# A change to a kernel

A Trainium2 kernel in raw Bass. Each change is traced through the code before it is run; then its result is given, and at the end why.

## The inputs

From the reference program:

~~~python
kernel_name = 'mk_decoder_postln_d1_seqx_r8_44c269'
~~~

The reference program's inputs, by name, type and shape:

~~~text
x: float32 [32, 64, 256]
ctx_512: float32 [32, 64, 64]
L0_attn_Wq: float32 [192, 256]
L0_attn_Wk: float32 [192, 256]
L0_attn_Wv: float32 [384, 256]
L0_attn_Wa: float32 [6, 256]
L0_attn_Wb: float32 [6, 256]
L0_attn_A_log: float32 [6]
L0_attn_dt_bias: float32 [6]
L0_attn_conv_q_w: float32 [192, 1, 4]
L0_attn_conv_k_w: float32 [192, 1, 4]
L0_attn_conv_v_w: float32 [384, 1, 4]
L0_attn_Wg: float32 [384, 256]
L0_attn_norm_w: float32 [64]
L0_attn_Wo: float32 [256, 384]
L0_xattn_q_norm_w: float32 [256]
L0_xattn_k_norm_w: float32 [64]
L0_xattn_w_out: float32 [256, 256]
L0_ffn_wa: float32 [256, 16]
L0_ffn_rg: float32 [16, 256, 128]
L0_ffn_rgb: float32 [16, 128]
L0_ffn_rw1: float32 [16, 256, 128]
L0_ffn_rb1: float32 [16, 128]
L0_ffn_rw2: float32 [16, 128, 256]
L0_ffn_rb2: float32 [16, 256]
L0_ffn_sg: float32 [2, 256, 128]
L0_ffn_sgb: float32 [2, 128]
L0_ffn_sw1: float32 [2, 256, 128]
L0_ffn_sb1: float32 [2, 128]
L0_ffn_sw2: float32 [2, 128, 256]
L0_ffn_sb2: float32 [2, 256]
~~~

## The kernel

This version passes the check below. Parts that the changes do not touch are left out, as marked.

~~~python
from contextlib import ExitStack
import numpy as np
import concourse.bass as bass
from concourse import mybir
F32 = mybir.dt.float32
BF16 = mybir.dt.bfloat16
U32 = mybir.dt.uint32
ALU = mybir.AluOpType
ACT = mybir.ActivationFunctionType
AXX = mybir.AxisListType.X
B, T, D = 32, 64, 256
NTOK = B * T
P = 128
NT = NTOK // P
KD = D // P
H, DK, DV = 6, 32, 64
HH = H // 2
KR = HH * DK
HV = H * DV
KSZ = 4
GT = 512
NG = NTOK // GT
SPG = GT // P
# ... lines 24 to 28 left out
NGATE = HV + 2 * H
NH, NKV, HD = 16, 4, 16
# ... lines 31 to 36 stand in the diff
C_ID = 0
# ... lines 38 to 44 left out
C_VM = C_KM + 8
# ... lines 46 to 52 stand in the diff
    f = np.arange(P)[None, :]
    t = np.arange(T)[None, :]
# ... lines 55 to 64 left out
    inv = (1.0 / np.float32(10000.0) ** (np.arange(0, HD, 2, dtype=np.float32) / np.float32(HD))).astype(np.float32)
    fr = np.outer(np.arange(T, dtype=np.float32), inv)
    emb = np.concatenate([fr, fr], -1)
    sign = np.where(np.arange(HD) < HD // 2, -1.0, 1.0)
# ... lines 69 to 74 stand in the diff
R_QN = R_DT + H
R_KN = R_QN + D
NROW = R_KN + CKV
W_TAP = 0
W_NORM = W_TAP + NCH * KSZ
W_GB = W_NORM + 1
W_B1 = W_GB + NE
NCOL = W_B1 + NE
def at(count):
    return count + HEAD
def alone(eng):
    eng.nop(nofuse=True)
def over(ap, axis, n):
    ap = ap.unsqueeze(axis)
# ... lines 89 to 95 stand in the diff
        engine_sems = {"pe": [], "act": [], "dve": [], "pool": []}
        def counted(engine, name):
            s = ctx.enter_context(nc.semaphore(name))
            engine_sems[engine].append(s)
            return s
        def dma_sem(name):
            return ctx.enter_context(nc.semaphore(name))
        def start_counts(eng, name):
            for s in engine_sems[name]:
# ... lines 105 to 127 stand in the diff
        small = sb("small", 8 * NT * H)
        work = sb("work", 12 * 1024)
        ident = consts[:, C_ID:C_ID + P]
        tmask = consts[:, C_TM:C_TM + T]
        ps = ctx.enter_context(nc.psum_tensor("ps", [P, 8, 512], F32))
        x3 = xn[:].rearrange("p (n d) -> p n d", d=D)
        xT3 = xT[:].rearrange("p (k n) -> p k n", k=KD)
        wc3 = wc[:].rearrange("p (k c) -> p k c", k=KD)
# ... lines 136 to 142 left out
        T_G, T_C, T_NK, T_RQ, T_A, T_B = range(6)
# ... lines 144 to 155 stand in the diff
        s_out = [dma_sem(f"out_done{u}") for u in range(2)]
        s_unit_in = [dma_sem(f"unit_in{u}") for u in range(2)]
        s_idb = counted("dve", "bf16_masks_ready")
# ... lines 159 to 244 left out
        s_w0 = counted("pe", "block_solves_ready")
# ... lines 246 to 251 left out
        s_og = counted("dve", "gated_ready")
# ... lines 253 to 263 left out
        s_rsd = counted("dve", "layernorm_scale_ready")
# ... lines 265 to 318 left out
        s_x2c = counted("dve", "second_layernorm_rows_kept")
        s_bn2 = counted("dve", "second_layernorm_stats_step")
        s_rqa = counted("act", "query_scale_act_step")
        s_rqd = counted("dve", "query_scale_ready")
# ... lines 323 to 351 stand in the diff
        s_lg = counted("pe", "router_logits_ready")
        s_el = counted("act", "router_exponentials_ready")
        s_rt = counted("dve", "routing_step")
# ... lines 355 to 358 left out
        s_acc0 = counted("dve", "outputs_started")
        s_h = counted("pe", "hidden_ready")
        s_ge = counted("act", "gate_branch_ready")
        s_yy = counted("dve", "hidden_product_ready")
        s_eo = counted("pe", "expert_output_ready")
        s_eot = counted("pe", "expert_output_tile_ready")
        s_ac = counted("dve", "expert_output_added")
        s_bn3 = counted("dve", "last_layernorm_stats_step")
# ... lines 367 to 377 stand in the diff
            sp.dma_start(consts[:], consts_d).then_inc(s_cst, 16)
            sp.dma_start(colp[:], col_d).then_inc(s_cst, 16)
# ... lines 380 to 386 stand in the diff
            sp.dma_start(wo3, wo_d.rearrange("(k p) c -> p k c", k=3)).then_inc(s_wo, 16)
# ... lines 388 to 394 stand in the diff
                    sp.wait_ge(s_rs, at(n + 1))
# ... lines 396 to 430 left out
            with sp.Fori(0, NT // 2) as i:
                for u in range(2):
# ... lines 433 to 435 left out
                    for z in range(2):
# ... lines 437 to 451 stand in the diff
                    sp.wait_ge(s_ob, at(n + 1))
# ... lines 453 to 464 stand in the diff
                pe.wait_ge(s_xs, at(g + 1))
                alone(pe)
                for m in range(SPG):
                    pe.wait_ge(s_gev, at(SPG * g + m - 1))
# ... lines 469 to 505 left out
                for m in range(SPG):
                    mm = pe.transpose(ps[:, 6, m * P:(m + 1) * P], ssb[:, m * P:(m + 1) * P], ident)
                mm.then_inc(s_sst, 1)
# ... lines 509 to 515 stand in the diff
                    n = 2 * i + u
# ... lines 517 to 519 left out
                    pe.matmul(ps[:, u, 0:H * T], consts[:, C_LTRI:C_LTRI + P],
# ... lines 521 to 603 left out
            with pe.Fori(0, NT // 2) as i:
# ... lines 605 to 653 left out
                for u in range(2):
                    n = 2 * i + u
                    pe.wait_ge(s_ove, at(n + 1))
                    alone(pe)
# ... lines 658 to 664 stand in the diff
                    pe.wait_ge(s_x2, at(n + 1))
# ... lines 666 to 671 left out
                for u in range(2):
# ... lines 673 to 676 left out
                    for k in range(KD):
# ... lines 678 to 683 stand in the diff
                    pe.wait_ge(s_cs, at(n + 1))
                    pe.wait_ge(s_cte, at(n - 1))
                    alone(pe)
                    pe.transpose(ps[0:NE, u, 0:P], combs[:, u, :], ident).then_inc(s_ct, 1)
                for u in range(2):
                    n = 2 * i + u
                    pe.wait_ge(s_cte, at(n + 1))
                    pe.wait_ge(s_acc0, at(n - 1))
# ... lines 692 to 726 stand in the diff
            act.wait_ge(s_cst, 48)
            with act.Fori(0, NG) as g:
# ... lines 729 to 813 left out
            with act.Fori(0, NT // 2) as i:
# ... lines 815 to 827 left out
                for u in range(2):
                    n = 2 * i + u
                    for f in range(2):
                        act.wait_ge(s_pt, at(2 * n + f + 1))
                        act.wait_ge(s_pv, at(n - 1))
                        act.activation(probT[:, u, f, :], ps[:, 6 + f, :], ACT.Copy).then_inc(s_pte, 1)
                for u in range(2):
# ... lines 835 to 837 left out
                    act.activation(oT[:, u].rearrange("p f n -> p (f n)"), ps[:, u, 0:D], ACT.Copy).then_inc(s_ove, 1)
            act.wait_ge(s_mv2, at(NT))
            act.activation(sd2, mv2[:, :, 1], ACT.Sqrt, bias=eps).then_inc(s_ln2a, 1)
            with act.Fori(0, NT // 2) as i:
                for u in range(2):
# ... lines 843 to 846 left out
                    act.activation(x2Ts[:, u], src, ACT.Copy)
                    act.activation(x2T3[:, :, bass.ds(n * P, P)], src, ACT.Copy).then_inc(s_x2e, 1)
                for u in range(2):
                    n = 2 * i + u
# ... lines 851 to 871 stand in the diff
                    act.wait_ge(s_bn3, at(2 * n + 2))
                    act.wait_ge(s_ri3, at(n - 1))
                    act.activation(sd3[:, u, :], mv3[:, u, 1:2], ACT.Sqrt, bias=eps).then_inc(s_sd3, 1)
        @block.vector
# ... lines 876 to 883 stand in the diff
                    r = ROWS[j]
# ... lines 885 to 924 left out
            with dve.Fori(0, NT // 2) as i:
                for u in range(2):
                    n = 2 * i + u
                    dve.wait_ge(s_kmm, at(n - 1))
                    for f in range(2):
                        ins = dve.tensor_tensor(blk[0:KR, u, f, 1], over(arena[0:KR, bass.ds(n * P + f * NTOK, P)], 1, HH),
# ... lines 931 to 933 left out
                    dve.tensor_tensor(est[:, u], est[:, u], over(small[:, bass.ds(n * H + T_C * NT * H, H)], 2, T),
                                      ALU.mult).then_inc(s_ec, 1)
# ... lines 936 to 940 left out
                    dve.tensor_tensor(rst[:, u].rearrange("p (f h) t -> p f (h t)", f=2), prod[:, :, 0], e2,
# ... lines 942 to 948 stand in the diff
            dve.wait_ge(s_kd, at(1))
            dve.tensor_reduce(rk, ksq.rearrange("p (n c) -> p n c", c=CKV), AXX, ALU.add).then_inc(s_kd, 1)
# ... lines 951 to 953 left out
            dve.tensor_tensor(ctx3, ctx3, over(rk, 2, CKV), ALU.mult).then_inc(s_kd, 1)
            dve.wait_ge(s_blk_in, 16 * 12)
# ... lines 956 to 962 stand in the diff
                    dve.wait_ge(s_z, at(n + 1))
                    dve.tensor_tensor(wsol[:, u, :], wsol[:, u, :], ps[:, 4 + u, 0:HV], ALU.subtract).then_inc(s_w2, 1)
                for u in range(2):
# ... lines 966 to 969 left out
                    dve.tensor_tensor(og[:, u, :], ps[:, 6 + u, 0:HV], sgr[:, u, :], ALU.mult).then_inc(s_og, 1)
                for u in range(2):
# ... lines 972 to 974 left out
                    dve.tensor_reduce(ms[:, u, :], osq[:, u, :].rearrange("p (h t) -> p h t", h=H), AXX,
                                      ALU.add).then_inc(s_ms, 1)
# ... lines 977 to 1005 left out
            with dve.Fori(0, NT // 2) as i:
# ... lines 1007 to 1026 left out
                for u in range(2):
# ... lines 1028 to 1030 left out
                    row = xn[:, bass.ds(n * D, D)]
# ... lines 1032 to 1044 left out
            with dve.Fori(0, NT // 2) as i:
                for u in range(2):
                    n = 2 * i + u
                    row = xn[:, bass.ds(n * D, D)]
                    dve.wait_ge(s_x2t, at(n - 1))
                    dve.wait_ge(s_x2c, at(n - 1))
                    dve.tensor_scalar(x2s[:, u, :], row, mv2_flat[:, bass.ds(2 * n, 1)], sd2[:, bass.ds(n, 1)],
                                      ALU.subtract, ALU.mult).then_inc(s_x2, 1)
                    dve.wait_ge(s_x2, at(n + 1))
                    alone(dve)
                    dve.tensor_copy(row, x2s[:, u, :]).then_inc(s_x2c, 1)
            steps = [0]
            def routed(ins):
                ins.then_inc(s_rt, 1)
                steps[0] += 1
                dve.wait_ge(s_rt, at(steps[0]))
# ... lines 1061 to 1065 left out
            for k, sel in enumerate((pick, pick2)):
                routed(dve.tensor_reduce(best[:, k], left, AXX, ALU.max))
                routed(dve.tensor_tensor(lower, left, over(best[:, k], 2, E), ALU.is_lt))
                routed(dve.scalar_tensor_tensor(lower, lower, 64.0, iota, ALU.mult, ALU.add))
                routed(dve.tensor_reduce(best[:, 2], lower, AXX, ALU.min))
                routed(dve.tensor_tensor(sel, iota, over(best[:, 2], 2, E), ALU.is_equal))
# ... lines 1072 to 1117 stand in the diff
                    row = xn[:, bass.ds(n * D, D)]
                    dve.wait_ge(s_ob, at(n - 1))
                    alone(dve)
                    dve.bn_stats(bn3[:, u, :], row).then_inc(s_bn3, 1)
                    dve.wait_ge(s_bn3, at(2 * n + 1))
                    alone(dve)
                    dve.bn_aggr(mv3[:, u, :], bn3[:, u, :]).then_inc(s_bn3, 1)
                for u in range(2):
                    n = 2 * i + u
                    row = xn[:, bass.ds(n * D, D)]
                    dve.wait_ge(s_sd3, at(n + 1))
                    dve.reciprocal(ri3[:, u, :], sd3[:, u, :]).then_inc(s_ri3, 1)
                    dve.wait_ge(s_ri3, at(n + 1))
                    dve.wait_ge(s_out[u], 16 * i + 16)
                    dve.tensor_scalar(ob[:, u, :], row, mv3[:, u, 0:1], ri3[:, u, :],
                                      ALU.subtract, ALU.mult).then_inc(s_ob, 1)
        @block.gpsimd
        def _(pool):
# ... lines 1136 to 1151 left out
            with pool.Fori(0, NT // 2) as i:
                for u in range(2):
# ... lines 1154 to 1158 left out
                    for f in range(2):
                        ins = pool.tensor_tensor(blk[0:KR, u, f, 0],
# ... lines 1161 to 1207 left out
            with pool.Fori(0, NT // 2) as i:
                for u in range(2):
# ... lines 1210 to 1215 left out
                    row = xn[:, bass.ds(n * D, D)]
                    pool.tensor_tensor(qt1[:, u, :], row, rope_q[0], ALU.mult)
                    for z in range(2):
                        ins = pool.tensor_tensor(qt2[:, u, :].rearrange(halves, h=NH, z=2)[:, :, z],
# ... lines 1220 to 1223 left out
                    pool.tensor_tensor(qr[:, u, :], qt1[:, u, :], qt2[:, u, :], ALU.add).then_inc(s_qr, 1)
                    pool.wait_ge(s_vin[u], 32 * (i + 1))
                    pool.wait_ge(s_pv, at(n - 1))
                    for s in range(2):
                        ins = pool.tensor_tensor(vblk[:, u, s].rearrange("p g (z c) -> p g z c", z=2),
# ... lines 1229 to 1232 left out
                for u in range(2):
# ... lines 1234 to 1236 left out
                    for f in range(2):
# ... lines 1238 to 1249 stand in the diff
    from concourse.bass_utils import run_bass_kernel_spmd as _run
    a = {k: _np.asarray(v) for k, v in inputs.items()}
    x = _np.ascontiguousarray(a["x"]).reshape(NTOK, D)
    wq, wk, wv = a["L0_attn_Wq"], a["L0_attn_Wk"], a["L0_attn_Wv"]
    cat = _np.concatenate
# ... lines 1255 to 1259 left out
    col[:, W_GB:W_GB + NE] = cat([a["L0_ffn_rgb"], a["L0_ffn_sgb"]]).T
    col[:, W_B1:W_B1 + NE] = cat([a["L0_ffn_rb1"], a["L0_ffn_sb1"]]).T
    row = cat([a["L0_attn_A_log"], a["L0_attn_dt_bias"], a["L0_xattn_q_norm_w"], a["L0_xattn_k_norm_w"]])
# ... lines 1263 to 1275 stand in the diff
    for name in arrays:
        arrays[name] = _np.ascontiguousarray(arrays[name], dtype=_np.float32)
        args.append(nc.dram_tensor(name + "_dram", arrays[name].shape, F32, kind="ExternalInput").ap())
    out = nc.dram_tensor("out_dram", (NTOK, D), F32, kind="ExternalOutput").ap()
# ... lines 1280 to 1282 left out
~~~

## The check

Each version is built for the chip and then run in the instruction-level simulator with its race detector on. The run must end, and the outputs must be finite and agree with the reference within bounds. A version can fail by a data race, a semaphore race, a deadlock, NaN or inf, wrong values, a read of memory that it has not written, or a refusal by the build. The simulator fills memory that was never written with NaN and refuses most reads of bytes that still belong to an earlier tile. The race detector takes semaphore waits and drains, with what follows from them, as order. Queue order serves between TensorE's matmuls and transposes, except in the row-tile case below; on another engine it does not order a compute instruction's write after an earlier compute instruction's read, whatever the distance. It also counts as data races, when nothing orders them, two engines on one PSUM bank and 32-partition quadrant, reads included; two matmuls from different row tiles of one tiling mode into one bank and quadrant; and two Pool instructions in which different Q7 cores both read or both write the same 16 partitions, the cores being counted from each operand's start partition. A wait on an engine's compute instruction covers its earlier compute instructions. Most reads of SBUF or PSUM bytes last written under another tensor's name are refused, padding included.

## Change 1, to the kernel above

~~~diff
--- before.py
+++ after.py
@@ -31,6 +31,8 @@
 CKV = NKV * HD
 E, SH, F = 16, 2, 128
 NE = E + SH
+NSLOT = 48
+EW = 2 * KD * F + D
 BL = 32
 HEAD = 16
 NEG = -1e30
@@ -46,7 +48,11 @@
 C_COS = C_VM + 32
 C_SIN = C_COS + HD
 C_IOTA = C_SIN + HD
-NCONST = C_IOTA + NE
+C_K128 = C_IOTA + NE
+C_TILE = C_K128 + NT
+C_PRE = C_TILE + NSLOT
+C_ONE = C_PRE + P
+NCONST = C_ONE + P
 def constants():
     c = np.zeros((P, NCONST), np.float32)
     p = np.arange(P)[:, None]
@@ -69,6 +75,10 @@
     c[:, C_COS:C_COS + HD] = np.tile(np.cos(emb), (2, 1))
     c[:, C_SIN:C_SIN + HD] = np.tile(np.sin(emb) * sign, (2, 1))
     c[:, C_IOTA:C_IOTA + NE] = np.arange(NE)[None, :]
+    c[:, C_K128:C_K128 + NT] = P * np.arange(NT)[None, :]
+    c[:, C_TILE:C_TILE + NSLOT] = np.arange(NSLOT)[None, :]
+    c[:, C_PRE:C_PRE + P] = p < f
+    c[:, C_ONE:C_ONE + P] = 1.0
     return c
 R_ALOG = 0
 R_DT = R_ALOG + H
@@ -89,7 +99,7 @@
     shape = list(ap.shape)
     shape[axis] = n
     return ap.to_broadcast(shape)
-def build(nc, xt_d, x_d, ctx_d, consts_d, row_d, col_d, wc_d, wg_d, wo_d, wout_d, wa_d, wexp_d, b2_d, out_d):
+def build(nc, xt_d, x_d, ctx_d, consts_d, row_d, col_d, wc_d, wg_d, wo_d, wout_d, wa_d, wexp_d, b2_d, bias_d, out_d):
     with ExitStack() as ctx:
         def sb(name, cols, dt=F32):
             return ctx.enter_context(nc.sbuf_tensor(name, [P, cols], dt))
@@ -105,23 +115,33 @@
                 eng.sem_inc(s, HEAD)
         scores_dr = nc.dram_tensor("scores_dr", [NT, P, H * T], F32, kind="Internal").ap()
         attend_dr = nc.dram_tensor("attend_dr", [NT, P, H * T], F32, kind="Internal").ap()
+        bias_dr = nc.dram_tensor("bias_dr", [3, E * 2 * F], BF16, kind="Internal").ap()
+        slots_dr = nc.dram_tensor("slots_dr", [(NSLOT + 4) * P, D], F32, kind="Internal").ap()
+        expert_dr = nc.dram_tensor("expert_dr", [NSLOT * P, D], F32, kind="Internal").ap()
         inverse_dr = nc.dram_tensor("inverse_dr", [2, 2, B, HH * BL * BL], F32, kind="Internal").ap()
+        BPC = E * 2 * F // P
         consts = sb("consts", NCONST)
         rowp = sb("rowp", NROW)
         colp = sb("colp", NCOL)
         idb = sb("idb", P, BF16)
+        onesb = sb("onesb", P, BF16)
         negb = sb("negb", 2 * T, BF16)
         xT = sb("xT", KD * NTOK)
         xn = sb("xn", NT * D)
         arena = sb("arena", 4 * NTOK)
-        vt = sb("vt", NT * HV)
-        sg = sb("sg", NT * HV)
+        vsg = sb("vsg", 2 * NT * HV)
+        vt = vsg[:, 0:NT * HV]
+        sg = vsg[:, NT * HV:2 * NT * HV]
         ab = sb("ab", NT * 2 * H)
         wc = sb("wc", KD * NCHAN)
         wg = sb("wg", KD * NGATE)
         wo = sb("wo", 3 * D)
         wout = sb("wout", KD * D)
         ctxn = sb("ctxn", NT * CKV)
+        zero = sb("zero", D)
+        brow = sb("brow", E * 2 * F, BF16)
+        bsp = sb("bsp", 3 * BPC)
+        bsb = sb("bsb", 3 * BPC, BF16)
         krope = sb("krope", NT * CKV)
         ropes = sb("ropes", 2 * D + 2 * CKV)
         n2 = sb("n2", NT * 2 * H)
@@ -144,12 +164,10 @@
         stats = small[:, 6 * NT * H:7 * NT * H]
         rq_tab = small[:, 7 * NT * H:7 * NT * H + NT]
         s_cst = dma_sem("constants_in")
-        s_wc = dma_sem("conv_weights_in")
-        s_wg = dma_sem("gate_weights_in")
+        s_wg = dma_sem("projection_weights_in")
         s_wo = dma_sem("out_weights_in")
         s_xt = [dma_sem(f"xt_in{g}") for g in range(NG)]
-        s_xn = dma_sem("x_in")
-        s_ctx = dma_sem("context_in")
+        s_xn = dma_sem("x_and_context_in")
         s_sc_out = [dma_sem(f"scores_out{u}") for u in range(2)]
         s_blk_in = dma_sem("blocks_in")
         s_inv_out = dma_sem("inverse_out")
@@ -323,29 +341,69 @@
         s_ln2a = counted("act", "second_layernorm_deviation_ready")
         s_ln2d = counted("dve", "second_layernorm_scale_ready")
         x2T3 = xT3
-        wbuf = vt[:, 0:2 * 768].rearrange("p (u c) -> p u c", u=2)
-        hbuf = vt[:, 1536:1536 + 2 * GT].rearrange("p (u c) -> p u c", u=2)
-        ybf = vt[:, 2560:2560 + 2 * GT].rearrange("p (u c) -> p u c", u=2)
-        x2s = vt[:, 3584:3584 + 2 * D].rearrange("p (u c) -> p u c", u=2)
-        x2Ts = vt[:, 4096:4096 + 2 * D].rearrange("p (u k n) -> p u k n", u=2, k=KD)
+        wres = vsg
+        wsh = work[:, 7768:7768 + SH * EW].rearrange("p (u c) -> p u c", u=SH)
+        hbuf = arena[:, 0:2 * GT].rearrange("p (u c) -> p u c", u=2)
+        ybf = arena[:, 1024:1024 + 2 * GT].rearrange("p (u c) -> p u c", u=2)
+        x2s = arena[:, 2048:2048 + 2 * D].rearrange("p (u c) -> p u c", u=2)
+        x2Ts = arena[:, 2560:2560 + 2 * D].rearrange("p (u k n) -> p u k n", u=2, k=KD)
         wab = sb("wab", KD * E)
         b2s = sb("b2s", D)
         def route(k):
-            return sg[:, k * NT * E:(k + 1) * NT * E].rearrange("p (n e) -> p n e", e=E)
-        elog, aff, lower, pick, pick2, spare = (route(k) for k in range(6))
-        elog_flat = sg[:, 0:NT * E]
-        comb_flat = sg[:, 2048:2048 + NT * NE]
-        best = sg[:, 6 * NT * E:6 * NT * E + 8 * NT].rearrange("p (k n) -> p k n", k=8)
-        comb = sg[:, 2048:2048 + NT * NE].rearrange("p (n e) -> p n e", e=NE)
-        combs = sg[:, 2400:2400 + 2 * NE].rearrange("p (u e) -> p u e", u=2)
-        combT = sg[:, 2448:2448 + 2 * P].rearrange("p (u n) -> p u n", u=2)
-        ob = sg[:, 2816:2816 + 2 * D].rearrange("p (u c) -> p u c", u=2)
-        bn3 = sg[:, 3328:3340].rearrange("p (u c) -> p u c", u=2)
-        mv3 = sg[:, 3340:3344].rearrange("p (u c) -> p u c", u=2)
-        sd3 = sg[:, 3344:3346].rearrange("p (u c) -> p u c", u=2)
-        ri3 = sg[:, 3346:3348].rearrange("p (u c) -> p u c", u=2)
+            return arena[:, 3072 + k * NT * E:3072 + (k + 1) * NT * E].rearrange("p (n e) -> p n e", e=E)
+        elog, aff, lower, pick, pick2, spare, chosen, cum, cum2, slot = (route(k) for k in range(10))
+        elog_flat = arena[:, 3072:3072 + NT * E]
+        best = arena[:, 5632:5632 + 8 * NT].rearrange("p (k n) -> p k n", k=8)
+        w_flat = arena[:, 5632 + 5 * NT:5632 + 7 * NT]
+        byexp = arena[:, 5760:5760 + 8 * E].rearrange("p (k e) -> p k e", k=8)
+        comb_flat = arena[:, 5888:5888 + NT * NE]
+        comb = comb_flat.rearrange("p (n e) -> p n e", e=NE)
+        combs = arena[:, 6176:6176 + 2 * NE].rearrange("p (u e) -> p u e", u=2)
+        combT = arena[:, 6212:6212 + 2 * P].rearrange("p (u n) -> p u n", u=2)
+        by_tile = arena[:, 6468:6468 + NSLOT * E].rearrange("p (j e) -> p j e", e=E)
+        expert_f = arena[:, 7236:7236 + NSLOT]
+        bn3 = arena[:, 7284:7296].rearrange("p (u c) -> p u c", u=2)
+        mv3 = arena[:, 7296:7300].rearrange("p (u c) -> p u c", u=2)
+        sd3 = arena[:, 7300:7302].rearrange("p (u c) -> p u c", u=2)
+        ri3 = arena[:, 7302:7304].rearrange("p (u c) -> p u c", u=2)
+        ob = arena[:, 7304:7304 + 2 * D].rearrange("p (u c) -> p u c", u=2)
+        slots_i = sb("slots_i", 2 * NT, U32)
+        idxs = sb("idxs", 2 * 8, U32)
+        expert_i = sb("expert_i", NSLOT, U32)
+        W4 = 4
+        xg = work[:, 0:W4 * D].rearrange("p (v c) -> p v c", v=W4)
+        xgT = work[:, 1024:1024 + W4 * D].rearrange("p (v k n) -> p v k n", v=W4, k=KD)
+        geb = work[:, 2048:2048 + W4 * F].rearrange("p (v c) -> p v c", v=W4)
+        yhb = work[:, 2560:2560 + W4 * F].rearrange("p (v c) -> p v c", v=W4)
+        yTb = work[:, 3072:3072 + W4 * F].rearrange("p (v c) -> p v c", v=W4)
+        yob = work[:, 3584:3584 + W4 * D].rearrange("p (v c) -> p v c", v=W4)
+        xst = work[:, 9304:9304 + 2 * 4 * D].rearrange("p (b c) -> p b c", b=2)
+        got = vsg[:, 0:2 * 8 * D].rearrange("p (b k c) -> p b k c", b=2, k=8)
+        s_zero_in = dma_sem("slots_cleared")
+        s_brow = dma_sem("biases_in_then_parts_out_then_rows_in")
+        s_wr = dma_sem("routed_weights_in")
+        s_scat = [dma_sem(f"rows_scattered{b}") for b in range(2)]
+        s_xg = [dma_sem(f"slot_rows_in{v}") for v in range(W4)]
+        s_yout = [dma_sem(f"slot_rows_out{v}") for v in range(W4)]
+        s_got = [dma_sem(f"expert_rows_in{b}") for b in range(2)]
+        s_bs = counted("dve", "bias_parts_ready")
+        s_mask = counted("dve", "chosen_experts_ready")
+        s_pre = counted("pe", "prefix_counts_ready")
+        s_comb = counted("dve", "combine_weights_ready")
+        s_slots = counted("dve", "slots_ready")
+        s_xst = counted("act", "rows_staged")
+        s_ix = counted("pool", "slot_numbers_staged")
+        s_xgt = counted("pe", "slot_rows_turned")
+        s_xge = counted("act", "slot_rows_turned_in_sbuf")
+        s_hh = counted("pe", "slot_hidden_ready")
+        s_gg = counted("act", "slot_gate_ready")
+        s_yh = counted("dve", "slot_product_ready")
+        s_yt = counted("pe", "slot_product_turned")
+        s_yte = counted("dve", "slot_product_turned_in_sbuf")
+        s_yo = counted("pe", "slot_output_ready")
+        s_yoe = counted("act", "slot_output_in_sbuf")
+        s_f1 = counted("dve", "expert_rows_added")
         s_rw = dma_sem("router_weights_in")
-        s_we = [dma_sem(f"expert_weights_in{u}") for u in range(2)]
         s_x2 = counted("dve", "second_layernorm_done")
         s_x2t = counted("pe", "tokens_turned")
         s_x2e = counted("act", "tokens_turned_in_sbuf")
@@ -367,11 +425,12 @@
         s_sd3 = counted("act", "last_layernorm_deviation_ready")
         s_ri3 = counted("dve", "last_layernorm_scale_ready")
         s_ob = counted("dve", "output_rows_ready")
-        ROUTE_STEPS = 21
         UIN = 1 + 2 + 8
         block = ctx.enter_context(nc.Block())
         @block.sync
         def _(sp):
+            for v in range(W4):
+                sp.sem_inc(s_yout[v], 16)
             for u in range(2):
                 sp.sem_inc(s_out[u], 16)
                 sp.sem_inc(s_sc_out[u], 16)
@@ -380,7 +439,7 @@
             sp.dma_start(rowp[:], row_d.partition_broadcast(P)).then_inc(s_cst, 16)
             sp.dma_start(xT3[:, :, 0:GT], xt_d.rearrange("(k p) n -> p k n", k=KD)[:, :, 0:GT]).then_inc(s_xt[0], 16)
             sp.dma_start(wg3, wg_d.rearrange("(k p) c -> p k c", k=KD)).then_inc(s_wg, 16)
-            sp.dma_start(wc3, wc_d.rearrange("(k p) c -> p k c", k=KD)).then_inc(s_wc, 16)
+            sp.dma_start(wc3, wc_d.rearrange("(k p) c -> p k c", k=KD)).then_inc(s_wg, 16)
             for g in range(1, NG):
                 sp.dma_start(xT3[:, :, g * GT:(g + 1) * GT],
                              xt_d.rearrange("(k p) n -> p k n", k=KD)[:, :, g * GT:(g + 1) * GT]).then_inc(s_xt[g], 16)
@@ -388,7 +447,15 @@
             sp.dma_start(wout3, wout_d.rearrange("(k p) c -> p k c", k=KD)).then_inc(s_wo, 16)
             sp.dma_start(x3, x_d.rearrange("(n p) d -> p n d", p=P)).then_inc(s_xn, 16)
             sp.dma_start(ctxn[:].rearrange("p (n c) -> p n c", c=CKV),
-                         ctx_d.rearrange("(n p) c -> p n c", p=P)).then_inc(s_ctx, 16)
+                         ctx_d.rearrange("(n p) c -> p n c", p=P)).then_inc(s_xn, 16)
+            sp.dma_start(bsp[:, 0:BPC], bias_d).then_inc(s_brow, 16)
+            sp.wait_ge(s_bs, at(1))
+            for j in range(NSLOT + 4):
+                sp.dma_start(slots_dr[j * P:(j + 1) * P], zero[:]).then_inc(s_zero_in, 16)
+            sp.wait_ge(s_bs, at(6))
+            sp.dma_start(bias_dr.rearrange("k (p c) -> p k c", p=P), bsb[:].rearrange("p (k c) -> p k c", k=3)).then_inc(s_brow, 16)
+            sp.wait_ge(s_brow, 32)
+            sp.dma_start(brow[0:3, :], bias_dr).then_inc(s_brow, 16)
             with sp.Fori(0, NT // 2) as i:
                 for u in range(2):
                     n = 2 * i + u
@@ -437,15 +504,28 @@
                         sp.dma_start(vdup[64 * z:64 * z + 64, u],
                                      ctx_d.rearrange("(n s k) c -> n k s c", s=2, k=T)[bass.ds(n, 1)]
                                      .rearrange("n k s c -> (n k) s c")).then_inc(s_vin[u], 16)
-            sp.wait_ge(s_w0, at(NT))
+            sp.wait_ge(s_og, at(NT))
+            sp.wait_ge(s_rsd, at(NT))
+            for e in range(0, E, 4):
+                sp.dma_start(wres[:, e * EW:(e + 4) * EW].rearrange("p (e c) -> p e c", e=4),
+                             wexp_d[e:e + 4].rearrange("e p c -> p e c")).then_inc(s_wr, 16)
+            sp.dma_start(wsh, wexp_d[E:NE].rearrange("e p c -> p e c")).then_inc(s_rw, 16)
             sp.dma_start(wab[:].rearrange("p (k e) -> p k e", k=KD),
                          wa_d.rearrange("(k p) e -> p k e", k=KD)).then_inc(s_rw, 16)
             sp.dma_start(b2s[0:NE, :], b2_d).then_inc(s_rw, 16)
-            with sp.Fori(0, NE // 2) as i:
-                for u in range(2):
-                    e = 2 * i + u
-                    sp.wait_ge(s_eo, at(4 * (e - 1)))
-                    sp.dma_start(wbuf[:, u, :], wexp_d[bass.ds(e, 1)].rearrange("e p c -> p (e c)")).then_inc(s_we[u], 16)
+            for b in range(2):
+                sp.wait_ge(s_scat[b], 16 * NT)
+            for v in range(W4):
+                sp.dma_start(xg[:, v, :], slots_dr[v * P:(v + 1) * P]).then_inc(s_xg[v], 16)
+            with sp.Fori(0, NSLOT // W4) as i:
+                for v in range(W4):
+                    j = W4 * i + v
+                    sp.wait_ge(s_xgt, at(j + 1))
+                    sp.dma_start(xg[:, v, :], slots_dr[bass.ds((j + W4) * P, P)]).then_inc(s_xg[v], 16)
+                for v in range(W4):
+                    j = W4 * i + v
+                    sp.wait_ge(s_yoe, at(j + 1))
+                    sp.dma_start(expert_dr[bass.ds(j * P, P)], yob[:, v, :]).then_inc(s_yout[v], 16)
             with sp.Fori(0, NT // 2) as i:
                 for u in range(2):
                     n = 2 * i + u
@@ -453,12 +533,13 @@
                     sp.dma_start(out_d[bass.ds(n * P, P)], ob[:, u, :]).then_inc(s_out[u], 16)
             for u in range(2):
                 sp.wait_ge(s_out[u], 16 * (NT // 2) + 16)
+            for v in range(W4):
+                sp.wait_ge(s_xg[v], 16 * (NSLOT // W4 + 1))
         @block.tensor
         def _(pe):
             start_counts(pe, "pe")
             pe.wait_ge(s_cst, 48)
-            pe.wait_ge(s_wg, 16)
-            pe.wait_ge(s_wc, 16)
+            pe.wait_ge(s_wg, 32)
             for g in range(NG):
                 pe.wait_ge(s_xt[g], 16)
             with pe.Fori(0, NG) as g:
@@ -509,7 +590,7 @@
             pe.wait_ge(s_n2, at(NG))
             pe.wait_ge(s_gev, at(NT))
             pe.wait_ge(s_conv, at(NCH * NG))
-            pe.wait_ge(s_idb, at(2))
+            pe.wait_ge(s_idb, at(3))
             alone(pe)
             with pe.Fori(0, NT // 2) as i:
                 for u in range(2):
@@ -658,7 +739,7 @@
                     for k in range(KD):
                         mm = pe.matmul(ps[:, u, D:2 * D], oT[:, u, k, :], wout3[:, k, :], start=(k == 0), stop=(k == KD - 1))
                     mm.then_inc(s_xp, 1)
-            pe.wait_ge(s_rw, 32)
+            pe.wait_ge(s_rw, 48)
             with pe.Fori(0, NT // 2) as i:
                 for u in range(2):
                     n = 2 * i + u
@@ -678,6 +759,11 @@
                         mm = pe.matmul(ps[:, 2 + u, 0:E], x2Ts[:, u, k, :], wab[:, k * E:(k + 1) * E],
                                        start=(k == 0), stop=(k == KD - 1))
                     mm.then_inc(s_lg, 1)
+            pe.wait_ge(s_mask, at(1))
+            pe.matmul(ps[:, 6, 0:NT * E], consts[:, C_PRE:C_PRE + P], chosen.rearrange("p n e -> p (n e)"),
+                      start=True, stop=True)
+            pe.matmul(ps[:, 7, 0:NT * E], consts[:, C_ONE:C_ONE + P], chosen.rearrange("p n e -> p (n e)"),
+                      start=True, stop=True).then_inc(s_pre, 1)
             with pe.Fori(0, NT // 2) as i:
                 for u in range(2):
                     n = 2 * i + u
@@ -692,35 +778,71 @@
                     alone(pe)
                     pe.matmul(ps[:, 2 + u, 0:D], combT[0:NE, u, :], b2s[0:NE, :], start=True, stop=True).then_inc(s_b2, 1)
             pe.wait_ge(s_acc0, at(NT))
-            alone(pe)
-            with pe.Fori(0, NE // 2) as i:
-                for k in range(2 * NG + 1):
-                    if k < 2 * NG:
-                        u, g = divmod(k, NG)
-                        m = 2 * NG * i + k
-                        if g == 0:
-                            pe.wait_ge(s_we[u], 16 * (i + 1))
-                        pe.wait_ge(s_yy, at(m - 1))
-                        alone(pe)
+            def shared_expert(u):
+                for g in range(NG + 1):
+                    m = NG * u + g
+                    if g < NG:
+                        if m >= 2:
+                            pe.wait_ge(s_yy, at(m - 1))
                         for w in range(2):
                             for c in range(KD):
                                 o = w * KD * F + c * F
-                                mm = pe.matmul(ps[:, 2 * w + k % 2, :], wbuf[:, u, o:o + F], x2T3[:, c, g * GT:(g + 1) * GT],
+                                mm = pe.matmul(ps[:, 2 * w + g % 2, :], wsh[:, u, o:o + F], x2T3[:, c, g * GT:(g + 1) * GT],
                                                start=(c == 0), stop=(c == KD - 1))
                         mm.then_inc(s_h, 1)
-                    if k > 0:
-                        u, g = divmod(k - 1, NG)
-                        m = 2 * NG * i + k - 1
+                    if g > 0:
+                        m = NG * u + g - 1
                         pe.wait_ge(s_yy, at(m + 1))
-                        alone(pe)
                         for t in range(SPG):
-                            pe.wait_ge(s_ac, at(SPG * (m - 1) + t + 1))
-                            alone(pe)
-                            mm = pe.matmul(ps[:, 4 + t, 0:D], ybf[:, (k - 1) % 2, t * P:(t + 1) * P],
-                                           wbuf[:, u, 2 * KD * F:2 * KD * F + D], start=True, stop=True)
+                            if m > 0:
+                                pe.wait_ge(s_ac, at(SPG * (m - 1) + t + 1))
+                            mm = pe.matmul(ps[:, 4 + t, 0:D], ybf[:, (g - 1) % 2, t * P:(t + 1) * P],
+                                           wsh[:, u, 2 * KD * F:EW], start=True, stop=True)
                             if t < SPG - 1:
                                 mm.then_inc(s_eot, 1)
                         mm.then_inc(s_eo, 1)
+            shared_expert(0)
+            pe.wait_ge(s_ac, at(NT))
+            pe.wait_ge(s_yy, at(NG))
+            pe.wait_ge(s_wr, 64)
+            pe.wait_ge(s_brow, 48)
+            pe.wait_ge(s_slots, at(1))
+            with pe.Fori(0, NSLOT // W4) as i:
+                for v in range(W4):
+                    j = W4 * i + v
+                    pe.wait_ge(s_xg[v], 16 * (i + 1))
+                    pe.wait_ge(s_yte, at(j - W4 + 1))
+                    alone(pe)
+                    for k in range(KD):
+                        mm = pe.transpose(ps[:, 2 * v, k * P:(k + 1) * P], xg[:, v, k * P:(k + 1) * P], ident)
+                    mm.then_inc(s_xgt, 1)
+                which = []
+                for v in range(W4):
+                    j = W4 * i + v
+                    e = pe.value_load(expert_i[0:1, bass.ds(j, 1)], min_val=0, max_val=E - 1)
+                    which.append(e)
+                    pe.wait_ge(s_xge, at(j + 1))
+                    pe.wait_ge(s_yoe, at(j - W4 + 1))
+                    alone(pe)
+                    h = ps[:, 2 * v + 1, 0:2 * F]
+                    pe.matmul(h, onesb[0:3, :], brow[0:3, bass.ds(e * (2 * F), 2 * F)], start=True, stop=False)
+                    for k in range(KD):
+                        mm = pe.matmul(h, xgT[:, v, k, :],
+                                       wres[:, bass.ds(e * EW + k * 2 * F, 2 * F)], start=False, stop=(k == KD - 1))
+                    mm.then_inc(s_hh, 1)
+                for v in range(W4):
+                    j = W4 * i + v
+                    pe.wait_ge(s_yh, at(j + 1))
+                    alone(pe)
+                    pe.transpose(ps[:, 2 * v, 2 * P:3 * P], yhb[:, v, :], ident).then_inc(s_yt, 1)
+                for v in range(W4):
+                    j = W4 * i + v
+                    pe.wait_ge(s_yte, at(j + 1))
+                    alone(pe)
+                    pe.matmul(ps[:, 2 * v + 1, D:2 * D], yTb[:, v, :], wres[:, bass.ds(which[v] * EW + 2 * KD * F, D)],
+                              start=True, stop=True).then_inc(s_yo, 1)
+            pe.wait_ge(s_yoe, at(NSLOT))
+            shared_expert(1)
         @block.scalar
         def _(act):
             start_counts(act, "act")
@@ -851,21 +973,44 @@
                     act.wait_ge(s_lg, at(n + 1))
                     alone(act)
                     act.activation(elog_flat[:, bass.ds(n * E, E)], ps[:, 2 + u, 0:E], ACT.Exp, scale=-1.0).then_inc(s_el, 1)
+            act.wait_ge(s_x2c, at(NT))
+            with act.Fori(0, NT // 8) as i:
+                for b in range(2):
+                    act.wait_ge(s_scat[b], 128 * i)
+                    alone(act)
+                    act.activation(xst[:, b, :], xn[:, bass.ds((2 * i + b) * 4 * D, 4 * D)], ACT.Copy).then_inc(s_xst, 1)
             with act.Fori(0, NT // 2) as i:
                 for u in range(2):
                     n = 2 * i + u
                     act.wait_ge(s_ct, at(n + 1))
                     act.wait_ge(s_b2, at(n - 1))
                     act.activation(combT[0:NE, u, :], ps[0:NE, u, 0:P], ACT.Copy).then_inc(s_cte, 1)
-            with act.Fori(0, NE // 2) as i:
-                for k in range(2 * NG):
-                    m = 2 * NG * i + k
-                    e = 2 * i + k // NG
+            def shared_expert(u):
+                for g in range(NG):
+                    m = NG * u + g
                     act.wait_ge(s_h, at(m + 1))
-                    act.wait_ge(s_yy, at(m - 1))
-                    alone(act)
-                    act.activation(hbuf[:, k % 2, :], ps[:, k % 2, :], ACT.Gelu,
-                                   bias=colp[:, bass.ds(e + W_GB, 1)]).then_inc(s_ge, 1)
+                    if m >= 2:
+                        act.wait_ge(s_yy, at(m - 1))
+                    act.activation(hbuf[:, g % 2, :], ps[:, g % 2, :], ACT.Gelu,
+                                   bias=colp[:, E + u + W_GB:E + u + W_GB + 1]).then_inc(s_ge, 1)
+            shared_expert(0)
+            with act.Fori(0, NSLOT // W4) as i:
+                for v in range(W4):
+                    j = W4 * i + v
+                    act.wait_ge(s_xgt, at(j + 1))
+                    act.wait_ge(s_hh, at(j - W4 + 1))
+                    act.activation(xgT[:, v].rearrange("p k n -> p (k n)"), ps[:, 2 * v, 0:D], ACT.Copy).then_inc(s_xge, 1)
+                for v in range(W4):
+                    j = W4 * i + v
+                    act.wait_ge(s_hh, at(j + 1))
+                    act.wait_ge(s_yh, at(j - W4 + 1))
+                    act.activation(geb[:, v, :], ps[:, 2 * v + 1, 0:F], ACT.Gelu).then_inc(s_gg, 1)
+                for v in range(W4):
+                    j = W4 * i + v
+                    act.wait_ge(s_yo, at(j + 1))
+                    act.wait_ge(s_yout[v], 16 * i + 16)
+                    act.activation(yob[:, v, :], ps[:, 2 * v + 1, D:2 * D], ACT.Copy).then_inc(s_yoe, 1)
+            shared_expert(1)
             with act.Fori(0, NT // 2) as i:
                 for u in range(2):
                     n = 2 * i + u
@@ -876,8 +1021,18 @@
         def _(dve):
             start_counts(dve, "dve")
             dve.wait_ge(s_cst, 48)
+            dve.memset(zero[:], 0.0).then_inc(s_bs, 1)
+            dve.memset(onesb[:], 1.0).then_inc(s_idb, 1)
             dve.tensor_copy(idb[:], ident).then_inc(s_idb, 1)
             dve.tensor_copy(negb[:], consts[:, C_NEG:C_NEG + 2 * T]).then_inc(s_idb, 1)
+            dve.wait_ge(s_brow, 16)
+            for k in range(3):
+                if k > 0:
+                    dve.wait_ge(s_bs, at(2 * k))
+                    dve.tensor_tensor(bsp[:, k * BPC:(k + 1) * BPC], bsp[:, (k - 1) * BPC:k * BPC],
+                                      bsb[:, (k - 1) * BPC:k * BPC], ALU.subtract).then_inc(s_bs, 1)
+                    dve.wait_ge(s_bs, at(2 * k + 1))
+                dve.tensor_copy(bsb[:, k * BPC:(k + 1) * BPC], bsp[:, k * BPC:(k + 1) * BPC]).then_inc(s_bs, 1)
             with dve.Fori(0, NG) as g:
                 for j in range(NCH):
                     m = NCH * g + j
@@ -942,7 +1097,7 @@
                                       ALU.mult).then_inc(s_rs, 1)
                     dve.tensor_tensor(ast[:, u].rearrange("p (f h) t -> p f (h t)", f=2), prod[:, :, 1], e2,
                                       ALU.mult).then_inc(s_as, 1)
-            dve.wait_ge(s_ctx, 16)
+            dve.wait_ge(s_xn, 32)
             dve.memset(eps, 1e-5).then_inc(s_zero, 1)
             dve.memset(eps16, HD * 1e-5).then_inc(s_zero, 1)
             dve.tensor_tensor(ksq, ctxn[:], ctxn[:], ALU.mult).then_inc(s_kd, 1)
@@ -956,7 +1111,7 @@
             invert(dve, s_invd, 0, 2, tmp_d)
             dve.wait_ge(s_as, at(NT))
             dve.memset(ps[:, 4:6, :], 0.0).then_inc(s_zero, 1)
-            dve.wait_ge(s_xn, 16)
+            dve.wait_ge(s_xn, 32)
             with dve.Fori(0, NT // 2) as i:
                 for u in range(2):
                     n = 2 * i + u
@@ -1072,46 +1227,99 @@
                 if k == 0:
                     routed(dve.scalar_tensor_tensor(spare, sel, -4.0, left, ALU.mult, ALU.add))
                     left = spare
+            dve.tensor_tensor(chosen, pick, pick2, ALU.add).then_inc(s_mask, 1)
+            dve.wait_ge(s_pre, at(1))
+            routed(dve.tensor_copy(slot, ps[:, 6, 0:NT * E].rearrange("p (n e) -> p n e", e=E)))
+            routed(dve.tensor_copy(cum, ps[:, 7, 0:NT * E].rearrange("p (n e) -> p n e", e=E)))
+            routed(dve.tensor_tensor(slot, slot, cum, ALU.subtract))
+            def running_sum(a, b, n):
+                d = 1
+                while d < n:
+                    dve.tensor_copy(b[:, 0:d], a[:, 0:d])
+                    routed(dve.tensor_tensor(b[:, d:n], a[:, d:n], a[:, 0:n - d], ALU.add))
+                    a, b, d = b, a, 2 * d
+                return a
+            upto = running_sum(cum, cum2, NT)
+            routed(dve.tensor_tensor(slot, slot, upto, ALU.add))
+            routed(dve.tensor_tensor(spare, over(upto[:, NT - 1], 2, NT), over(consts[:, C_K128:C_K128 + NT], 1, E), ALU.is_gt))
+            routed(dve.tensor_reduce(byexp[:, 0], spare, AXX, ALU.add))
+            routed(dve.tensor_copy(byexp[:, 1], byexp[:, 0]))
+            last = running_sum(byexp[:, 1], byexp[:, 2], E)
+            routed(dve.tensor_tensor(byexp[:, 3], last, byexp[:, 0], ALU.subtract))
+            routed(dve.tensor_scalar(byexp[:, 3], byexp[:, 3], float(P), None, ALU.mult))
+            routed(dve.tensor_tensor(slot, slot, over(byexp[:, 3], 1, NT), ALU.add))
+            for k, sel in enumerate((pick, pick2)):
+                routed(dve.tensor_tensor(lower, sel, slot, ALU.mult))
+                routed(dve.tensor_reduce(best[:, 3 + k], lower, AXX, ALU.add))
+                routed(dve.tensor_copy(slots_i[:].rearrange("p (n k) -> p n k", k=2)[:, :, k], best[:, 3 + k]))
+            routed(dve.tensor_tensor(by_tile, over(last, 1, NSLOT), over(consts[:, C_TILE:C_TILE + NSLOT], 2, E), ALU.is_le))
+            routed(dve.tensor_reduce(expert_f, by_tile, AXX, ALU.add))
+            routed(dve.tensor_scalar(expert_f, expert_f, float(E - 1), None, ALU.min))
+            dve.tensor_copy(expert_i[:], expert_f).then_inc(s_slots, 1)
             routed(dve.tensor_tensor(best[:, 3], best[:, 0], best[:, 1], ALU.add))
             routed(dve.reciprocal(best[:, 4], best[:, 3]))
             for k, sel in enumerate((pick, pick2)):
                 routed(dve.tensor_tensor(best[:, 5 + k], best[:, k], best[:, 4], ALU.mult))
                 routed(dve.tensor_tensor(sel, sel, over(best[:, 5 + k], 2, E), ALU.mult))
-            routed(dve.memset(comb, 1.0))
-            routed(dve.tensor_tensor(comb[:, :, 0:E], pick, pick2, ALU.add))
+            dve.wait_ge(s_mask, at(1))
+            dve.tensor_tensor(comb[:, :, 0:E], pick, pick2, ALU.add).then_inc(s_comb, 1)
+            dve.memset(comb[:, :, E:NE], 1.0).then_inc(s_comb, 1)
             dve.wait_ge(s_x2c, at(NT))
             with dve.Fori(0, NT // 2) as i:
                 for u in range(2):
                     n = 2 * i + u
                     row = xn[:, bass.ds(n * D, D)]
                     dve.wait_ge(s_b2, at(n + 1))
+                    dve.wait_ge(s_xst, at(NT // 4))
                     dve.scalar_tensor_tensor(row, row, 2.0, ps[:, 2 + u, 0:D], ALU.mult, ALU.add).then_inc(s_acc0, 1)
-            with dve.Fori(0, NE // 2) as i:
-                def add_outputs(k):
-                    g = k % NG
-                    m = 2 * NG * i + k
-                    e = 2 * i + k // NG
-                    for t in range(SPG):
-                        n = SPG * g + t
-                        if t < SPG - 1:
-                            dve.wait_ge(s_eot, at(3 * m + t + 1))
-                        else:
-                            dve.wait_ge(s_eo, at(m + 1))
-                        dve.wait_ge(s_ac, at(2 * NG * SPG * i + k * SPG + t - NG * SPG + 1))
-                        row = xn[:, n * D:(n + 1) * D]
-                        dve.scalar_tensor_tensor(row, ps[:, 4 + t, 0:D], comb_flat[:, bass.ds(e + n * NE, 1)], row,
-                                                 ALU.mult, ALU.add).then_inc(s_ac, 1)
-                for k in range(2 * NG + 1):
-                    if k < 2 * NG:
-                        m = 2 * NG * i + k
-                        e = 2 * i + k // NG
+            def shared_expert(u):
+                for g in range(NG + 1):
+                    if g < NG:
+                        m = NG * u + g
                         dve.wait_ge(s_ge, at(m + 1))
-                        dve.wait_ge(s_eo, at(m - 1))
-                        dve.scalar_tensor_tensor(ybf[:, k % 2, :], ps[:, 2 + k % 2, :], colp[:, bass.ds(e + W_B1, 1)],
-                                                 hbuf[:, k % 2, :], ALU.add, ALU.mult).then_inc(s_yy, 1)
-                    if k > 0:
-                        add_outputs(k - 1)
-            dve.wait_ge(s_ac, at(NE * NT))
+                        if m >= 2:
+                            dve.wait_ge(s_eo, at(m - 1))
+                        dve.scalar_tensor_tensor(ybf[:, g % 2, :], ps[:, 2 + g % 2, :], colp[:, E + u + W_B1:E + u + W_B1 + 1],
+                                                 hbuf[:, g % 2, :], ALU.add, ALU.mult).then_inc(s_yy, 1)
+                    if g > 0:
+                        m = NG * u + g - 1
+                        for t in range(SPG):
+                            n = SPG * (g - 1) + t
+                            if t < SPG - 1:
+                                dve.wait_ge(s_eot, at(3 * m + t + 1))
+                            else:
+                                dve.wait_ge(s_eo, at(m + 1))
+                            if u > 0:
+                                dve.wait_ge(s_ac, at(n + 1))
+                            row = xn[:, n * D:(n + 1) * D]
+                            dve.tensor_tensor(row, ps[:, 4 + t, 0:D], row, ALU.add).then_inc(s_ac, 1)
+            dve.wait_ge(s_acc0, at(NT))
+            shared_expert(0)
+            with dve.Fori(0, NSLOT // W4) as i:
+                for v in range(W4):
+                    j = W4 * i + v
+                    dve.wait_ge(s_gg, at(j + 1))
+                    dve.wait_ge(s_yt, at(j - W4 + 1))
+                    dve.tensor_tensor(yhb[:, v, :], ps[:, 2 * v + 1, F:2 * F], geb[:, v, :], ALU.mult).then_inc(s_yh, 1)
+                for v in range(W4):
+                    j = W4 * i + v
+                    dve.wait_ge(s_yt, at(j + 1))
+                    dve.wait_ge(s_yo, at(j - W4 + 1))
+                    dve.tensor_copy(yTb[:, v, :], ps[:, 2 * v, 2 * P:3 * P]).then_inc(s_yte, 1)
+            shared_expert(1)
+            dve.wait_ge(s_ac, at(2 * NT))
+            with dve.Fori(0, NT // 8) as i:
+                for b in range(2):
+                    dve.wait_ge(s_got[b], 128 * (i + 1))
+                    for t in range(4):
+                        n = 8 * i + 4 * b + t
+                        row = xn[:, bass.ds(n * D, D)]
+                        for k in range(2):
+                            if k > 0:
+                                dve.wait_ge(s_f1, at(2 * n + 1))
+                            dve.scalar_tensor_tensor(row, got[:, b, 2 * t + k, :], w_flat[:, bass.ds(n + k * NT, 1)], row,
+                                                     ALU.mult, ALU.add).then_inc(s_f1, 1)
+            dve.wait_ge(s_f1, at(2 * NT))
             with dve.Fori(0, NT // 2) as i:
                 for u in range(2):
                     n = 2 * i + u
@@ -1238,12 +1446,40 @@
                         ins = pool.tensor_tensor(kblk[:, u, f], over(kqT[:, u, 0, f, :], 1, 8),
                                                  over(consts[:, C_KM:C_KM + 8], 2, P), ALU.mult)
                     ins.then_inc(s_kb, 1)
-            pool.wait_ge(s_rt, at(ROUTE_STEPS))
+            pool.wait_ge(s_slots, at(1))
+            pool.wait_ge(s_zero_in, 16 * (NSLOT + 4))
+            with pool.Fori(0, NT // 8) as i:
+                for b in range(2):
+                    pool.wait_ge(s_scat[b], 128 * i)
+                    pool.tensor_copy(idxs[:, 8 * b:8 * b + 8], slots_i[:, bass.ds((2 * i + b) * 8, 8)]).then_inc(s_ix, 1)
+                    pool.wait_ge(s_xst, at(2 * i + b + 1))
+                    pool.wait_ge(s_ix, at(2 * i + b + 1))
+                    alone(pool)
+                    for c in range(8):
+                        pool.indirect_dma_start(
+                            out=slots_dr, out_offset=bass.IndirectOffsetOnAxis(ap=idxs[:, 8 * b + c:8 * b + c + 1], axis=0),
+                            in_=xst[:, b, c // 2 * D:(c // 2 + 1) * D], in_offset=None).then_inc(s_scat[b], 16)
+            pool.wait_ge(s_comb, at(2))
             with pool.Fori(0, NT // 2) as i:
                 for u in range(2):
                     n = 2 * i + u
                     pool.wait_ge(s_ct, at(n - 1))
                     pool.tensor_copy(combs[:, u, :], comb_flat[:, bass.ds(n * NE, NE)]).then_inc(s_cs, 1)
+            for v in range(W4):
+                pool.wait_ge(s_yout[v], 16 * (NSLOT // W4) + 16)
+            pool.wait_ge(s_yo, at(NSLOT))
+            with pool.Fori(0, NT // 8) as i:
+                for b in range(2):
+                    m = NT // 4 + 2 * i + b
+                    pool.wait_ge(s_f1, at(8 * (2 * i + b - 2) + 8))
+                    pool.tensor_copy(idxs[:, 8 * b:8 * b + 8], slots_i[:, bass.ds((2 * i + b) * 8, 8)]).then_inc(s_ix, 1)
+                    pool.wait_ge(s_ix, at(m + 1))
+                    alone(pool)
+                    for c in range(8):
+                        pool.indirect_dma_start(
+                            out=got[:, b, c, :], out_offset=None, in_=expert_dr,
+                            in_offset=bass.IndirectOffsetOnAxis(ap=idxs[:, 8 * b + c:8 * b + c + 1], axis=0)
+                        ).then_inc(s_got[b], 16)
 def kernel(**inputs):
     import numpy as _np
     import concourse.bacc as _bacc
@@ -1263,13 +1499,16 @@
     g = cat([a["L0_ffn_rg"], a["L0_ffn_sg"]])
     w1 = cat([a["L0_ffn_rw1"], a["L0_ffn_sw1"]])
     w2 = cat([a["L0_ffn_rw2"], a["L0_ffn_sw2"]])
-    lay = lambda w: w.reshape(NE, KD, P, F).transpose(0, 2, 1, 3).reshape(NE, P, KD * F)
+    lay = lambda w: w.reshape(-1, KD, P, F).transpose(0, 2, 1, 3).reshape(-1, P, KD * F)
+    pair = lambda u, w: cat([u.reshape(-1, KD, P, F), w.reshape(-1, KD, P, F)], axis=3).transpose(0, 2, 1, 3).reshape(-1, P, 2 * KD * F)
     arrays = {
         "xt": x.T, "x": x, "ctx": a["ctx_512"].reshape(NTOK, CKV), "consts": constants(),
         "row": row.reshape(NROW), "col": col,
         "wc": cat([wq, wk, wv]).T, "wg": cat([a["L0_attn_Wg"], a["L0_attn_Wa"], a["L0_attn_Wb"]]).T,
         "wo": a["L0_attn_Wo"].T, "wout": a["L0_xattn_w_out"].T, "wa": a["L0_ffn_wa"],
-        "wexp": cat([lay(g), lay(w1), w2], axis=2), "b2": cat([a["L0_ffn_rb2"], a["L0_ffn_sb2"]]),
+        "wexp": cat([cat([pair(g[0:E], w1[0:E]), w2[0:E]], axis=2), cat([lay(g[E:NE]), lay(w1[E:NE]), w2[E:NE]], axis=2)]),
+        "b2": cat([a["L0_ffn_rb2"], a["L0_ffn_sb2"]]),
+        "bias": cat([a["L0_ffn_rgb"], a["L0_ffn_rb1"]], axis=1).reshape(P, E * 2 * F // P),
     }
     nc = _bacc.Bacc("TRN2", target_bir_lowering=False, num_devices=1)
     args = []
~~~

### Trace

1. The diff, hunk by hunk.
   - Constants: NSLOT=48, EW=768, and four const blocks (16+48+128+128 columns).
   - `build` gains `bias_d`, DRAM scratch `bias_dr`, `slots_dr`, `expert_dr`, and SBUF `onesb`, `zero`, `brow`, `bsp`, `bsb`. `vt` and `sg` become halves of `vsg`.
   - Semaphores `s_wc` and `s_ctx` merge into `s_wg` and `s_xn`.
   - Views: `wres` and `got` in `vsg`; routing buffers in `arena`; `wsh`, `xst` and slot buffers in `work`. About 32 semaphores are added.
   - SP: bias split, slot clearing, expert loads, slot loads and stores.
   - PE: prefix counts, two shared experts, routed loop over 48 slots.
   - ACT: staging, Gelu, copies. DVE: bias parts, slot arithmetic, products, final adds. Pool: scatter and gather.
   - Host: weight layout `pair`, array `bias`.

2. Layout. `vsg` has 2·16·384 = 12288 columns, and `wres` needs 16·768 = 12288. In `arena`, the routes end at 5632, `best` at 5760, `byexp` at 5888, `comb` at 6176, `combs` at 6212, `combT` at 6468, `by_tile` at 7236, `expert_f` at 7284, `ob` at 7816, below 8192. In `work`, `yob` ends at 4608, `wsh` spans 7768..9304 and `xst` ends at 11352 of 12288. No two new views that live together overlap. Which earlier attention buffers sit in `arena` or above column 7768 of `work` is left out.

3. Space. The five large tensors take 163840 B. The other printed ones, with `wab` and `b2s`, take about 33000 B. The growth is 256+1024+8192+384+192+1280+128+64+192 = 11712 B. With about 540 known older const columns the sum is near 210700 B, against about 208 KiB usable (the Trainium skill's SBUF page). The remaining const blocks and any further tensors are left out, so the total cannot be formed; the margin is thin, and this stays a risk.

4. Bias parts. `zero` brings `s_bs` to 1 and the k=0 copy to 2. k=1 waits for 2, subtracts (3), waits for 3, copies (4); k=2 ends at 6. SP waits `at(6)`, stores `bsb` (`s_brow` to 32), waits 32, loads `brow` (48); PE waits 48. Could one wait be met by different DMAs? The second is issued only after DVE passed 16, and the third only after 32. Closed. `onesb` is covered by `s_idb, at(3)`.

5. Merged semaphores. `s_wg` and `s_xn` each count two DMAs and every printed wait asks for 32. `s_rw` has three DMAs (`wsh`, `wab`, `b2s`) and PE waits 48. `s_wr` has four and PE waits 64. All full totals.

6. `wres` over `vt` and `sg`. SP waits `s_og, at(NT)` and `s_rsd, at(NT)`. The gated product consumes `sgr`, and the `wsol` work on DVE precedes it. The lines that fill `sgr` are left out; `s_og` follows from its writer.

7. Prefix and slots. `C_PRE` is p<f, so `matmul` gives an exclusive prefix over partitions, and bank 7 gives tile totals. `slot` = prefix − total + inclusive sum: right.
   - `running_sum` with n=16 runs d=1,2,4,8. The unrouted copy writes b[0:d], its neighbour b[d:n]; the wait on the neighbour covers it before either half is read.
   - `spare` as [P,E,NT] fits since both are 16. Counting totals > 128k gives ceil(total/128). Tiles number at most 32+15 = 47, below 48.
   - `expert_f` counts ends ≤ j, clipped to 15.
   - Is `pick` overwritten by weights while `chosen` still reads it? `chosen` is followed by many routed waits on later DVE instructions, which cover it. Closed.

8. Scatter. Batch (i,b) covers four tiles and eight index columns, matching `c // 2`. Each batch adds 128 to `s_scat[b]`; refills of `xst` and `idxs` wait for `128 * i`, and SP waits 256 on both. Clearing is waited as 52·16. Slot rows are unique by construction, so the DMAs in flight write different rows. How the detector forms the footprint of an indirect write is not printed.

9. Before the shared expert. DVE overwrites `xn` only after `s_xst, at(NT // 4)` = 4, the full count of 2·2. Banks 6 and 7, read by DVE for prefixes, are rewritten by PE after `s_acc0, at(NT)`, later in DVE's stream. ACT needs scatters for its second staging trip; these need `s_slots`, which DVE produces before it needs ACT. No cycle.

10. Shared expert. m runs 0..3, then 4..7. At m=4, `s_yy at(3)` frees `hbuf[0]` used by m=2, and `s_eo at(3)` frees `ybf[0]`. Row n at u=1 waits `s_ac at(n + 1)`; u=0 follows `s_acc0, at(NT)`. `s_eot` counts three per m, matching `3 * m + t + 1`. Closed.

11. Routed loop, j=0, j=4, j=47. At j=4 (v=0) the transpose waits `s_yte` ≥ at(1), freeing bank 0. The hidden matmul waits `s_xge at(5)` and `s_yoe at(1)`, freeing bank 1. ACT reads bank 1 for Gelu, then DVE after `s_gg`; the output matmul follows `s_yte`, a later DVE instruction than `s_yh`. So no two engines meet in a bank. `xgT`, `geb`, `yhb`, `yTb` each wait for the prior reader at j−3. `yob[v]` waits `16 * i + 16`, with 16 supplied at start. At j=47 SP loads rows of tile 51, inside 52; its final wait is 16·13.

12. PSUM group. The bias matmul has start=True, then two fp32 ones add to the same 256 columns. The output's start=True clears bits only; the Trainium skill's PSUM page says data stay. Is the K=3 matmul on a different row tile from the K=128 ones? Both start at partition 0, and the detector rule concerns different tiles of one mode. Queue order serves. `e * EW + 512 + 256` reaches 12288 at e=15: in bounds.

13. Values. `pair` places gate and w1 side by side per k, as `k * 2 * F` reads; `bias` flattened as [E,2F] matches `e * (2 * F)`. Three bf16 parts retain the bias closely. b2 still enters by `combT`; shared weight 1 permits plain adds.

14. Gather. Pool waits all `s_yout` at 208 and `s_yo, at(NSLOT)`, so `expert_dr` is complete and `wres` is no longer read when `got` lands. Could `idxs` still be read by a scatter? SP's `s_scat` waits precede slot loads and hence `s_yout`. At i=1,b=0, `s_f1 at(8)` is batch 0's eight adds; at i=1,b=1 it is 16. DVE waits 128·(i+1). `w_flat` is `best[5:7]`, indexed n+k·16. Closed.

15. Nothing printed fails. The riskiest new access is `got` over the routed weights, closed by `pool.wait_ge(s_yo, at(NSLOT))`. Residual risks are the thin SBUF margin, the unseen users of `work`/`arena`, and indirect-write footprints. The forecast is a pass.

Verdict before the run: it passes the check (chance of passing: 69 in 100).

### Result

The version passed the check.

## Why change 1 passed

A near version deadlocked:

~~~text
DeadlockException: Deadlock detected!
simulate(): machine quiescent with 5 timeline(s) still parked — deadlock:
  Core 0: PL waits for ACT, ACT waits for PL.
  The program has branches, so an instruction said to be still to come may never run.
  Core 0: PL is stuck at I-4192 (EventSemaphore, just before kernel.py:1459): rows_staged (Sem222) is 16 and must be >= 17. ACT I-2127 (Activation, kernel.py:981) would add 1, but comes 2 instructions after I-2116, where ACT is stuck; 1 more instruction would add to it.
[cut]
~~~

From that version to this one:

~~~diff
--- before.py
+++ after.py
@@ -977,5 +977,5 @@
             with act.Fori(0, NT // 8) as i:
                 for b in range(2):
-                    act.wait_ge(s_scat[b], 128 * i + 16)
+                    act.wait_ge(s_scat[b], 128 * i)
                     alone(act)
                     act.activation(xst[:, b, :], xn[:, bass.ds((2 * i + b) * 4 * D, 4 * D)], ACT.Copy).then_inc(s_xst, 1)
~~~

The place most easily broken is the start of the scatter handshake. Pool scatters only after `pool.wait_ge(s_xst, at(2 * i + b + 1))`, which asks for raw value 17 first (HEAD is 16). ACT supplies that increment only after its own wait on `s_scat[b]`, which only Pool's scatters increment. The printed code gives `s_scat` no starting credit, unlike `s_yout` and `s_out`, which SP raises by 16 and whose waits carry `+ 16`.

`act.wait_ge(s_scat[b], 128 * i)` asks for 0 on the first trip, so ACT stages both buffers unaided. On the second it asks for 128, exactly the eight scatters at 16 each from that buffer's first batch. Pool has its own `128 * i` wait before issuing the next batch, so 128 cannot be reached by later scatters.

The near version asked for `128 * i + 16`: 16 at i = 0, with nothing to supply it. The message shows this: `rows_staged` is 16 and must be >= 17, ACT I-2127 would add 1 but comes after I-2116 where ACT is stuck, and Pool and ACT wait for each other. I-2116 is likely the `s_scat` wait, which the message does not quote. The deciding rule, from the code: a first-trip wait may ask only for increments that do not depend on it.

On a chip. No chip run of this version is shown, and a pass in the simulator leaves that open.

The trace in hindsight. Steps 8 and 9 decided it: refills wait for `128 * i`, and ACT needs scatters only "for its second staging trip". Neither step worked out the zero at i = 0 or noted that `s_scat` has no credit, and step 15 ranked `got` as riskier.

The recounts hold: 11712 B of growth, 128 per batch, 256 in total, 208 on `s_yout`, 16·13 on `s_xg`.

Step 6 rested on left-out lines for the fill of `sgr`, and step 2 left the older users of `work` and `arena` open. The result settles for this checker the SBUF margin of step 3, those old users, and the indirect-write footprint of step 8.

To carry over. When two engines hand a double buffer back and forth, evaluate each reuse wait at the first trip and match any constant such as `+ 16` to an actual starting credit on that semaphore, or to increments that do not depend on that wait. Then check that later trips ask for the full total of every DMA issued so far on that semaphore.
